# A change to a kernel

A Trainium2 kernel in raw Bass. Each change is traced through the code before it is run; then its result is given, and at the end why.

## The inputs

From the reference program:

~~~python
kernel_name = 'mk_recurrent_d1_jaxref_r8_5a8500'
~~~

The reference program's inputs, by name, type and shape:

~~~text
L0_attn_x: float32 [16, 512, 128]
L0_attn_time_maa_k: float32 [128]
L0_attn_time_maa_v: float32 [128]
L0_attn_time_maa_r: float32 [128]
L0_attn_time_decay: float32 [16]
L0_attn_time_faaaa: float32 [16]
L0_attn_Wr: float32 [128, 128]
L0_attn_br: float32 [128]
L0_attn_Wk: float32 [128, 128]
L0_attn_bk: float32 [128]
L0_attn_Wv: float32 [128, 128]
L0_attn_bv: float32 [128]
L0_attn_Wo: float32 [128, 128]
L0_attn_bo: float32 [128]
L0_ffn_gate_W: float32 [8, 128]
L0_ffn_w1_e: float32 [8, 128, 512]
L0_ffn_w3_e: float32 [8, 128, 512]
L0_ffn_w2_e: float32 [8, 512, 128]
L0_ffn_w1_s: float32 [8, 128, 64]
L0_ffn_w3_s: float32 [8, 128, 64]
L0_ffn_w2_s: float32 [8, 64, 128]
~~~

## The kernel

This version passes the check below. Parts that the changes do not touch are left out, as marked.

~~~python
import itertools
from contextlib import ExitStack
import numpy as np
import concourse.bass as bass
from concourse import mybir
F32, F16, I32 = mybir.dt.float32, mybir.dt.float16, mybir.dt.int32
ALU = mybir.AluOpType
ACT = mybir.ActivationFunctionType
AX = mybir.AxisListType.X
P = 128
HEADS, HD = 16, 8
Q = 64
CH = P // Q
GROUP = 32
GROUPS = P // GROUP
HPG = GROUP // HD
SEQ = 512
TPS = SEQ // P
EXPERTS, WIDTH = 8, 512
FC = WIDTH // P
EW = 3 * WIDTH
# ... lines 22 to 27 stand in the diff
    j, i = p % Q, np.arange(Q)
# ... lines 29 to 36 stand in the diff
        "same": (i[None, :] == j[:, None]) / (SW * SW),
        "step": np.repeat(i[None, :], P, 0),
        "to_end": -(Q - 1 - j[:, None]),
        "rank": np.repeat(EXPERTS - np.arange(EXPERTS)[None, :], P, 0),
        "units": np.repeat(UNIT * np.arange(routed)[None, :], P, 0),
        "ones": np.ones((P, 1)),
        "count": np.repeat(np.arange(max(P, 2 * routed))[None, :], P, 0),
        "token": p[:, None] + 1 + P * np.arange(16)[None, :],
    }
    at, out = 0, []
    for name, a in parts.items():
        a = np.asarray(a, np.float32)
# ... lines 49 to 51 left out
    return np.concatenate(out, 1)
def build(nc, nb, x, decay, per_head, maa, wT, bias, bias_rows, gateT, w1e, w3e, w2e, w1s, w3s, w2s, const, out):
# ... lines 54 to 58 left out
    NG = nb // 4
    NA = TPS * NG
# ... lines 61 to 65 left out
    with ctx:
        def sb(name, shape, dt=F32):
            return ctx.enter_context(nc.sbuf_tensor(name, shape, dt))
        def carve(*regions):
            left = [[r, 0] for r in regions]
            def take(shape, dt=F32):
                n = int(np.prod(shape[1:]))
                words = n if dt != F16 else n // 2
                for r in left:
                    if r[1] + words <= r[0].shape[1]:
                        v = r[0][:, r[1]:r[1] + words]
                        r[1] += words
                        break
                else:
                    raise ValueError("no room")
                if dt != F32:
                    v = v.bitcast(dt)
                names = "abcde"[:len(shape) - 1]
                if len(names) > 1:
                    v = v.rearrange(f"p ({' '.join(names)}) -> p {' '.join(names)}", **dict(zip(names, shape[1:])))
                return v
# ... lines 87 to 91 left out
        sem = Semaphores()
        cst = sb("cst", [P, const.shape[1]])
        def C(name):
            at, n = CONST[name]
            return cst[:, at:at + n]
# ... lines 97 to 100 left out
        FREE_EXPERTS = 3
# ... lines 102 to 107 left out
        take = carve(ffn[:, 0:NT // 2, :].rearrange("p a b -> p (a b)"))
# ... lines 109 to 117 left out
        banks = ctx.enter_context(nc.psum_tensor("banks", [P, 8, 512], F32))
        psum = [banks[:, i, :] for i in range(8)]
# ... lines 120 to 124 left out
        take = carve(hidden[:, :])
# ... lines 126 to 131 left out
        take = carve(ffn[:, NT // 2:, :].rearrange("p a b -> p (a b)"))
# ... lines 133 to 146 left out
        take = carve(*[t[:, :, :].rearrange("p a b -> p (a b)").bitcast(F32) for t in (sxh, sxl)])
# ... lines 148 to 152 left out
        take = carve(srows[:, :, :, :].rearrange("p a b c -> p (a b c)"))
        hot_lane = take([P, NHOT, P], F16)
        take = carve(ybuf[:, :, :, :].rearrange("p a b c -> p (a b c)"))
        hot_block = take([P, NHOT, NBLK], F16)
        take = carve(ybuf[:, :, :, :].rearrange("p a b c -> p (a b c)"))
        base = take([P, 3, NBLK])
        found = take([P, NBLK])
        early = carve(wwords[:, FREE_EXPERTS * EW // 2:EXPERTS * EW // 2])
# ... lines 161 to 163 left out
        eun = early([P, ROUTED, EXPERTS])
# ... lines 165 to 167 left out
        dec = sb("dec", [P, 1])
        hdc = sb("hdc", [P, 2 * HEADS])
# ... lines 170 to 172 left out
        wmat = sb("wmat", [P, HEADS, Q])
        wtmp = early([P, HEADS, Q])
        wk = sb("wk", [P, P])
        wb = sb("wb", [P, Q])
# ... lines 177 to 187 stand in the diff
        brh = early([P, 3 * P], F16)
# ... lines 189 to 197 stand in the diff
        kt32 = take([P, 2, 4, P])
        v32 = take([P, 2, 4, P])
# ... lines 200 to 207 stand in the diff
        gt = take([P, 2, 512])
        res = take([P, 2, 512])
        x_rows = x.rearrange("b (t p) d -> b p t d", p=P)
        x_unit = x.rearrange("(g b) (t p) d -> g t p b d", b=4, p=P)
        out_unit = out.rearrange("(g b) (t p) d -> g t p b d", b=4, p=P)
        block = ctx.enter_context(nc.Block())
        V, A, T, G = nc.vector, nc.scalar, nc.tensor, nc.gpsimd
# ... lines 215 to 222 left out
        def where(u):
            return u // NG, u % NG
        def of_step(j):
            u, c = divmod(j, 2)
# ... lines 227 to 238 left out
        HOT_FIRST, HOT_SLOTS = 2, 2 * 24
# ... lines 240 to 244 left out
        NJ = 2 * NA
        def splits_of(v, h):
            if v >= 3 and (2 * v + h) % 3 != 2:
                n = 3 + sum((2 * w + g) % 3 != 2 for w in range(3, v + 1) for g in range(2) if (w, g) < (v, h))
                if n < 3 * (EXPERTS + 1):
                    return divmod(n, 3)
            return None
        @block.sync
        def sync_program(e):
            def sp_start():
                for b in range(nb):
                    nc.sync.dma_start(rows[:, b * TPS:(b + 1) * TPS, :], x_rows[b]).then_inc(sem[f"x_in{b}"], 16)
# ... lines 257 to 263 stand in the diff
                    nc.sync.dma_start(bro[i:i + 1, :], bias_rows).then_inc(sem["bias_in"], 16)
            def sp_weights(k):
                s, e = k % 2, expert_of(k)
                if k >= 2:
                    nc.sync.wait_ge(sem["w_lo"], 3 * (k - 1))
                w1, w3, w2 = (w1s, w3s, w2s) if e == EXPERTS else (w1e[e], w3e[e], w2e[e])
                for i, w in enumerate((w1, w3, w2)):
                    dst = stage[:, s, i * WIDTH:(i + 1) * WIDTH]
                    if e == EXPERTS and i < 2:
                        w = w.rearrange("n d f -> d n f")
                        dst = dst.rearrange("p (n f) -> p n f", n=8)
                    elif i == 2:
                        w = (w.rearrange("n f d -> (n f) d") if e == EXPERTS else w).rearrange("(c p) d -> p c d", p=P)
                        dst = dst.rearrange("p (c d) -> p c d", d=P)
                    nc.sync.dma_start(dst, w).then_inc(sem[f"w_in{s}"], 16)
# ... lines 279 to 289 left out
            def sp_fetch(u):
# ... lines 291 to 293 left out
                if u >= 2:
                    nc.sync.wait_ge(sem["res"], u - 1)
                nc.sync.dma_start(xin[:, u % 2, :, :], x_unit[g, tt]).then_inc(sem[f"x_again{u % 2}"], 16)
            def sp_end(u):
                tt, g = where(u)
                nc.sync.wait_ge(sem["res"], u + 1)
                nc.sync.dma_start(out_unit[g, tt], res[:, u % 2, :].rearrange("p (b d) -> p b d", b=4)).then_inc(sem[f"stored{u % 2}"], 16)
# ... lines 301 to 322 left out
            for s in range(2):
                e.wait_ge(sem[f"stored{s}"], 16 * len(range(s, NA, 2)))
        @block.gpsimd
        def pool_program(e):
            def pool_prologue():
                for t in (xh, xl):
                    for b in range(nb):
                        G.memset(t[:, b * XS:b * XS + 2], 0.0).then_inc(sem["zero_cols"], 1)
            def pool_norm(b):
                G.wait_ge(sem["shift"], b + 1)
                for t in range(b * TPS + TPS // 2, (b + 1) * TPS):
                    G.tensor_scalar(rows[:, t, :], rows[:, t, :], rstd[:, t:t + 1], shift[:, t:t + 1],
                                         ALU.mult, ALU.add).then_inc(sem["normed_g"], 1)
            def pool_lanes():
                G.wait_ge(sem["lanes"], 3)
                for n in range(NHOTS):
                    t, k = hot_of(n)
                    if n >= NHOT:
                        G.wait_ge(sem["hot_used"], n - NHOT + 1)
                    G.tensor_scalar(hot_lane[:, n % NHOT, :], count16[:, 0:P], lane_f[k][:, t:t + 1],
                                    C("token")[:, t % 16:t % 16 + 1], ALU.is_equal, ALU.mult).then_inc(sem["hot_lane"], 1)
            def pool_sorted(r):
                if r == 0:
                    G.wait_ge(sem["normed_out"], 16 * nb)
                    G.wait_ge(sem["source"], 1)
                if r >= NXB:
                    G.wait_ge(sem["s_flipped"], r - NXB + 1)
                for t in range(TPU):
                    G.indirect_dma_start(srows[:, r % NXB, t, :], None, rows_in,
                                         bass.IndirectOffsetOnAxis(source[:, r * TPU + t:r * TPU + t + 1], 0)
                                         ).then_inc(sem[f"s_in{r % NXB}"], 16)
            def pool_state0():
                G.wait_ge(sem["w_hi"], 3 * (EXPERTS + 1))
                G.wait_ge(sem["w_lo"], 3 * (EXPERTS + 1))
                G.memset(st[0], 0.0).then_inc(sem["ready"], 1)
            def pool_mask(j):
                u, c, g = of_step(j)
                if last_step(j) >= 0:
                    G.wait_ge(sem["state"], last_step(j) + 1)
                if j == 0:
                    G.wait_ge(sem["ready"], 1)
                    G.wait_ge(sem["down"], NU)
                if u >= 2:
                    G.wait_ge(sem["inter"], u - 1)
# ... lines 367 to 372 stand in the diff
                    for i in range(NYB):
                        G.wait_ge(sem[f"y_stored{i}"], 16 * len(range(i, ROUTED, NYB)))
                if u >= 2 and b == 0:
                    G.wait_ge(sem["moe"], 4 * (u - 1))
                t = tile(u, b)
                for k in range(2):
                    G.indirect_dma_start(picked[k][:, u % 2, b, :], None, rows_out,
                                              bass.IndirectOffsetOnAxis(pos[k][:, t:t + 1], 0)).then_inc(sem[f"picked{u % 2}"], 16)
            def pool_add(u):
                G.wait_ge(sem["first_gated"], 4 * (u + 1))
                if u == 0:
                    G.wait_ge(sem["y_out"], SHARED)
                p0 = picked[0][:, u % 2, :, :]
                G.tensor_tensor(p0, p0, of_unit(u, ffn), ALU.add).then_inc(sem["first_added"], 1)
            pool_prologue()
            for b in range(nb):
                pool_norm(b)
            pool_lanes()
# ... lines 391 to 413 stand in the diff
                A.wait_ge(sem["vare"], b + 1)
                A.activation(std[:, b * TPS:(b + 1) * TPS], vare[:, b * TPS:(b + 1) * TPS], ACT.Sqrt).then_inc(sem["std"], 1)
            def act_norm(b):
                A.wait_ge(sem["shift"], b + 1)
                for t in range(b * TPS, b * TPS + TPS // 2):
                    A.activation(rows[:, t, :], rows[:, t, :], ACT.Identity, bias=shift[:, t:t + 1],
                                      scale=rstd[:, t:t + 1]).then_inc(sem["normed_a"], 1)
            def act_flip(b):
                A.wait_ge(sem["flipped"], b + 1)
                A.copy(xh[:, b * XS + 2:(b + 1) * XS], psum[b % 4][:, :]).then_inc(sem["x_hi"], 1)
            def act_split_w(k, part):
# ... lines 425 to 427 left out
                if (e, part) == (FREE_EXPERTS, 0):
                    A.wait_ge(sem["aconst_ready"], 1)
                    A.wait_ge(sem["unit_experts"], 1)
                at = part * WIDTH
                A.mul(wh[:, e * EW + at:e * EW + at + WIDTH], stage[:, s, at:at + WIDTH], SW).then_inc(sem["w_hi"], 1)
            def act_route():
                A.wait_ge(sem["shifted"], 2)
                A.activation(ta[:, :, :], ta[:, :, :], ACT.Exp, scale=1.0 / SW).then_inc(sem["exps"], 1)
                A.activation(pick[:, :], pick[:, :], ACT.Exp, scale=1.0 / SW).then_inc(sem["exps"], 1)
            def act_sorted(v):
                r = v - SHARED
                A.wait_ge(sem["s_flipped"], r + 1)
                A.copy(sxh[:, r % NXB, :], psum[6 + r % 2][:, 0:UNIT]).then_inc(sem["s_hi"], 1)
            def act_up(v, h):
                i = 2 * v + h
                A.wait_ge(sem["up"], i + 1)
                A.activation(sg[:, i % 2, :], psum[2 * (i % 2)][:, :], ACT.Silu, scale=1.0 / SW).then_inc(sem["silu"], 1)
            def act_split(v, h):
                i = 2 * v + h
                A.wait_ge(sem["gated"], i + 1)
                A.copy(guh[:, v % 2, h * 2 * UNIT:(h + 1) * 2 * UNIT], gu[:, i % 2, :]).then_inc(sem["gu_hi"], 1)
            def act_down(v):
                A.wait_ge(sem["down"], v + 1)
                src = psum[4 + v % 2][:, 0:UNIT]
                if not routed(v):
                    A.mul(ffn[:, v * TPU:(v + 1) * TPU, :].rearrange("p t d -> p (t d)"), src,
                               0.5 / 8 / SW / SW).then_inc(sem["y_out"], 1)
                else:
                    r = v - SHARED
                    if r >= NYB:
# ... lines 458 to 464 stand in the diff
                A.wait_ge(sem["rates"], 5)
                A.activation(wmat[:, :, :], wtmp[:, :, :], ACT.Exp, scale=-1.0).then_inc(sem["decays"], 1)
                A.activation(wk[:, :].rearrange("p (h n) -> p h n", n=HD), rep(rates[:, :], HD), ACT.Exp,
                                  scale=C("to_end")).then_inc(sem["decays"], 1)
# ... lines 469 to 475 stand in the diff
                v3 = psum[0].rearrange("p (s c) -> p s c", s=2)
                A.copy(v32[:, u % 2, 2 * i:2 * i + 2, :], v3[:, :, P:2 * P]).then_inc(sem["v32"], 1)
            def act_r(u):
# ... lines 479 to 481 left out
                A.activation(r32[:, u % 2, :], psum[1], ACT.Identity, bias=brs[:, 0:1]).then_inc(sem["r32"], 1)
            def act_mask(u, q):
                A.wait_ge(sem["r32"], u + 1)
# ... lines 485 to 488 left out
                A.mul(rm[:, u % 2, q, :], r32[:, u % 2, :], C("slot")[:, q:q + 1]).then_inc(sem["rmask"], 1)
            def act_k(u):
                A.wait_ge(sem["k_proj"], u + 1)
# ... lines 492 to 497 stand in the diff
                    A.wait_ge(sem["gates"], 2)
                for b in range(4):
                    t = tile(u, b)
                    A.mul(picked[0][:, u % 2, b, :], picked[0][:, u % 2, b, :], gates[0][:, t:t + 1]).then_inc(sem["first_gated"], 1)
            def act_moe(u):
                s = u % 2
                A.wait_ge(sem["moe"], 4 * (u + 1))
                if u >= 2:
                    A.wait_ge(sem["res"], u - 1)
                A.activation(gt[:, s, :], mo[:, s, :, :].rearrange("p b d -> p (b d)"), ACT.Silu).then_inc(sem["moe_silu"], 1)
# ... lines 508 to 520 left out
            for v in range(NU + 1):
                if v == SHARED:
                    act_sorted(v)
                for h in range(2):
# ... lines 525 to 527 left out
                    if h == 0 and routed(v) and v + 1 < NU:
                        act_sorted(v + 1)
                    if splits_of(v, h):
                        act_split_w(*splits_of(v, h))
# ... lines 532 to 551 stand in the diff
                if now:
                    act_moe(u)
        @block.vector
        def dve_program(e):
            def dve_prologue():
                V.wait_ge(sem["const_in"], 16)
                V.tensor_copy(not_before[:, :], C("not_before")).then_inc(sem["tri"], 1)
                V.memset(ones16[:, :], 1.0).then_inc(sem["tri"], 1)
                V.tensor_copy(count16[:, :], C("count")).then_inc(sem["lanes"], 1)
                V.wait_ge(sem["gate_in"], 16)
                V.tensor_scalar(gate32[:, :], gate32[:, :], SW, None, ALU.mult).then_inc(sem["gate_s"], 1)
# ... lines 563 to 565 left out
                V.tensor_tensor(gatel[:, :], gate32[:, :], gateh[:, :], ALU.subtract).then_inc(sem["gate_s"], 1)
# ... lines 567 to 576 left out
            def dve_norm(b):
# ... lines 578 to 581 left out
                V.scalar_tensor_tensor(shift[:, T4], mv[:, T4, 0], -1.0, rstd[:, T4], ALU.mult, ALU.mult).then_inc(sem["shift"], 1)
            def dve_flip(b):
                V.wait_ge(sem["x_hi"], b + 1)
                V.tensor_tensor(xl[:, b * XS + 2:(b + 1) * XS], psum[b % 4][:, :], xh[:, b * XS + 2:(b + 1) * XS],
                                     ALU.subtract).then_inc(sem["x_lo"], 1)
            def dve_split_w(k, part):
# ... lines 588 to 592 left out
                V.scalar_tensor_tensor(wl[:, e * EW + at:e * EW + at + WIDTH], stage[:, s, at:at + WIDTH], SW,
                                            wh[:, e * EW + at:e * EW + at + WIDTH], ALU.mult, ALU.subtract).then_inc(sem["w_lo"], 1)
            routed_step = itertools.count(1)
            def dve_choose():
                rank = C("rank").unsqueeze(1).to_broadcast([P, NT, EXPERTS])
                V.wait_ge(sem["logits"], nb)
                V.tensor_copy(lg[:, :, :], psum[7][:, 0:NT * EXPERTS].rearrange("p (t e) -> p t e", e=EXPERTS)).then_inc(sem["route"], 1)
                V.wait_ge(sem["route"], next(routed_step))
                cur = lg
                for k in range(2):
                    V.tensor_reduce(top[k][:, :], cur[:, :, :], AX, ALU.max).then_inc(sem["route"], 1)
                    V.wait_ge(sem["route"], next(routed_step))
                    V.tensor_tensor(ta[:, :, :], cur[:, :, :], rep(top[k][:, :], EXPERTS), ALU.is_equal).then_inc(sem["route"], 1)
                    V.wait_ge(sem["route"], next(routed_step))
                    V.tensor_tensor(ta[:, :, :], ta[:, :, :], rank, ALU.mult).then_inc(sem["route"], 1)
                    V.wait_ge(sem["route"], next(routed_step))
                    V.tensor_reduce(pick[:, :], ta[:, :, :], AX, ALU.max).then_inc(sem["route"], 1)
                    V.wait_ge(sem["route"], next(routed_step))
                    V.tensor_tensor(oh[k][:, :, :], rep(pick[:, :], EXPERTS), rank, ALU.is_equal).then_inc(sem["route"], 1)
                    V.wait_ge(sem["route"], next(routed_step))
                    if k == 0:
                        V.scalar_tensor_tensor(tb[:, :, :], oh[0][:, :, :], -3e38, lg[:, :, :], ALU.mult, ALU.add).then_inc(sem["route"], 1)
                        V.wait_ge(sem["route"], next(routed_step))
                        cur = tb
                V.tensor_tensor(chosen[:, :, :], oh[0][:, :, :], oh[1][:, :, :], ALU.add).then_inc(sem["route"], 1)
                V.wait_ge(sem["route"], next(routed_step))
                V.tensor_tensor(ta[:, :, :], lg[:, :, :], rep(top[0][:, :], EXPERTS), ALU.subtract).then_inc(sem["shifted"], 1)
                V.tensor_tensor(pick[:, :], top[1][:, :], top[0][:, :], ALU.subtract).then_inc(sem["shifted"], 1)
            def dve_places():
# ... lines 622 to 645 left out
                V.wait_ge(sem["route"], next(routed_step))
                for k in range(2):
                    V.tensor_tensor(tb[:, :, :], posn[:, :, :], oh[k][:, :, :], ALU.mult).then_inc(sem["route"], 1)
                    V.wait_ge(sem["route"], next(routed_step))
                    V.tensor_reduce(posf[:, :], tb[:, :, :], AX, ALU.add).then_inc(sem["route"], 1)
                    V.wait_ge(sem["route"], next(routed_step))
# ... lines 652 to 668 left out
            def dve_source():
                V.wait_ge(sem["hot_used"], NHOTS)
                part = [psum[6 + g // 2][:, g % 2 * NBLK:(g % 2 + 1) * NBLK] for g in range(4)]
                for g in range(1, 4):
                    V.tensor_scalar(base[:, g - 1, :], part[g], 0.0, 16.0 * P * g, ALU.is_gt, ALU.mult).then_inc(sem["sum_step"], 1)
                V.wait_ge(sem["sum_step"], 3)
                V.scalar_tensor_tensor(found[:, :], part[0], -1.0, base[:, 0, :], ALU.add, ALU.add).then_inc(sem["sum_step"], 1)
                for n, more in enumerate((base[:, 1, :], base[:, 2, :], part[1], part[2], part[3])):
                    V.wait_ge(sem["sum_step"], 4 + n)
                    V.tensor_tensor(found[:, :], found[:, :], more, ALU.add).then_inc(sem["sum_step"], 1)
                V.wait_ge(sem["sum_step"], 9)
                V.tensor_scalar(source[:, :], found[:, :], 0.0, None, ALU.max).then_inc(sem["source"], 1)
            def dve_unit_experts():
                V.tensor_tensor(eun[:, :, 1:EXPERTS], rep(C("units")[:, 0:ROUTED], EXPERTS - 1),
                                     rep_mid(begins[:, 1:EXPERTS], ROUTED), ALU.is_ge).then_inc(sem["route"], 1)
                V.wait_ge(sem["route"], next(routed_step))
                V.tensor_reduce(eidf[:, :], eun[:, :, 1:EXPERTS], AX, ALU.add).then_inc(sem["route"], 1)
                V.wait_ge(sem["route"], next(routed_step))
                V.tensor_copy(eid[:, :], eidf[:, :]).then_inc(sem["unit_experts"], 1)
            def dve_gates():
                V.wait_ge(sem["exps"], 2)
                V.tensor_reduce(zsum[:, :], ta[:, :, :], AX, ALU.add).then_inc(sem["route"], 1)
                V.wait_ge(sem["route"], next(routed_step))
                V.reciprocal(zsum[:, :], zsum[:, :]).then_inc(sem["route"], 1)
                V.wait_ge(sem["route"], next(routed_step))
                V.tensor_scalar(gates[0][:, :], zsum[:, :], 0.5, None, ALU.mult).then_inc(sem["gates"], 1)
                V.wait_ge(sem["gates"], 1)
                V.tensor_tensor(gates[1][:, :], pick[:, :], gates[0][:, :], ALU.mult).then_inc(sem["gates"], 1)
            def dve_sorted(v):
                r = v - SHARED
                V.wait_ge(sem["s_hi"], r + 1)
                V.tensor_tensor(sxl[:, r % NXB, :], psum[6 + r % 2][:, 0:UNIT], sxh[:, r % NXB, :],
                                     ALU.subtract).then_inc(sem["s_lo"], 1)
            def dve_up(v, h):
# ... lines 703 to 706 left out
                V.tensor_tensor(gu[:, i % 2, :], sg[:, i % 2, :], psum[2 * (i % 2) + 1][:, :], ALU.mult).then_inc(sem["gated"], 1)
            def dve_split(v, h):
                i = 2 * v + h
                V.wait_ge(sem["gu_hi"], i + 1)
                s = slice(h * 2 * UNIT, (h + 1) * 2 * UNIT)
# ... lines 712 to 718 stand in the diff
                V.wait_ge(sem["rates"], 4)
                V.tensor_scalar(nrate[:, :], rate[:, :], -1.0, None, ALU.mult).then_inc(sem["aconst"], 1)
                V.wait_ge(sem["aconst"], next(const_step))
                V.tensor_tensor(wtmp[:, :, :], rep(rates[:, :], Q), rep_mid(C("gap"), HEADS), ALU.mult).then_inc(sem["rates"], 1)
            def dve_masks():
                V.wait_ge(sem["decays"], 4)
                V.tensor_tensor(wmat[:, :, :], wmat[:, :, :], rep_mid(C("later"), HEADS), ALU.mult).then_inc(sem["aconst"], 1)
                V.wait_ge(sem["aconst"], next(const_step))
                V.tensor_tensor(wtmp[:, :, :], rep(hdc[:, HEADS:2 * HEADS], Q), rep_mid(C("same"), HEADS), ALU.mult).then_inc(sem["aconst"], 1)
                V.wait_ge(sem["aconst"], next(const_step))
                V.tensor_tensor(wmat[:, :, :], wmat[:, :, :], wtmp[:, :, :], ALU.add).then_inc(sem["aconst"], 1)
                V.wait_ge(sem["aconst"], next(const_step))
                V.tensor_scalar(omx[:, :], mx[:, :], -1.0, 1.0, ALU.mult, ALU.add).then_inc(sem["aconst"], 1)
                V.wait_ge(sem["aconst"], next(const_step))
            def dve_proj_weights():
                for i in range(3):
                    V.tensor_scalar(ws32[:, i, :], w32[:, i, :], omx[:, i:i + 1], SW, ALU.mult, ALU.mult).then_inc(sem["aconst"], 1)
# ... lines 736 to 741 stand in the diff
                V.wait_ge(sem["aconst"], next(const_step))
                V.tensor_scalar(brs[:, :], brk[:, :], SW, None, ALU.mult).then_inc(sem["aconst"], 1)
                V.wait_ge(sem["aconst"], next(const_step))
            def dve_bias_rows():
                V.wait_ge(sem["bias_in"], 32)
                V.tensor_scalar(bro[0:2, :], bro[0:2, :], SW, None, ALU.mult).then_inc(sem["aconst"], 1)
                V.wait_ge(sem["aconst"], next(const_step))
                V.tensor_copy(brh[0:2, :], bro[0:2, :]).then_inc(sem["aconst"], 1)
                V.wait_ge(sem["aconst"], next(const_step))
                V.tensor_tensor(brl[0:2, :], bro[0:2, :], brh[0:2, :], ALU.subtract).then_inc(sem["aconst"], 1)
                V.wait_ge(sem["aconst"], next(const_step))
                V.memset(brw[:, :], 0.0).then_inc(sem["aconst"], 1)
                V.wait_ge(sem["aconst"], next(const_step))
                V.tensor_scalar(bro[0:2, :], brh[0:2, :], C("ident")[0:2, 0:1], None, ALU.mult).then_inc(sem["aconst"], 1)
                V.wait_ge(sem["aconst"], next(const_step))
# ... lines 757 to 765 stand in the diff
                V.tensor_tensor(kt32[:, u % 2, 2 * i:2 * i + 2, :], v3[:, :, 0:P], rep_mid(wk[:, :], 2),
# ... lines 767 to 779 stand in the diff
                V.wait_ge(sem["local"], n + 1)
                if n >= 2:
                    V.wait_ge(sem["av"], 2 * (n - 1))
                o = a32[:, p, 2 * half:2 * half + 2, :].rearrange("p g (b d) -> p g b d", b=2)
                a = banks[:, 2 + 2 * half:4 + 2 * half, :].rearrange("p g (b d) -> p g b d", b=2)
                w = wmat[:, 2 * half * HPG:2 * (half + 1) * HPG, :].rearrange("p (g q) i -> p g (q i)", q=HPG)
                V.tensor_tensor(o, a, w.unsqueeze(2).to_broadcast([P, 2, 2, HPG * Q]), ALU.mult).then_inc(sem["a_dec"], 1)
            def dve_select(n):
                u, p = divmod(n, 2)
# ... lines 789 to 802 stand in the diff
                V.tensor_tensor(yint[:, u % 2, :].rearrange("p (a i) -> p a i", i=Q),
                                psum[0].rearrange("p (a i) -> p a i", i=Q),
                                rep_mid(wb[:, :], 4 * CH), ALU.mult).then_inc(sem["yint"], 1)
            def dve_moe(u):
                s = u % 2
                V.wait_ge(sem["first_added"], u + 1)
                if u >= 2:
                    V.wait_ge(sem["moe_silu"], u - 1)
                for b in range(4):
                    t = tile(u, b)
                    V.scalar_tensor_tensor(mo[:, s, b, :], picked[1][:, s, b, :], gates[1][:, t:t + 1], picked[0][:, s, b, :],
                                           ALU.mult, ALU.add).then_inc(sem["moe"], 1)
            def dve_gate(u):
                s = u % 2
                V.wait_ge(sem["s_out"], u + 1)
# ... lines 818 to 824 stand in the diff
                V.wait_ge(sem["s_read"], u + 1)
                V.wait_ge(sem[f"x_again{s}"], 16 * (u // 2 + 1))
                V.tensor_tensor(res[:, s, :], res[:, s, :], xin[:, s, :, :].rearrange("p b d -> p (b d)"),
                                ALU.add).then_inc(sem["res"], 1)
# ... lines 829 to 842 left out
            for v in range(NU):
                if v == SHARED:
                    dve_sorted(v)
                for h in range(2):
# ... lines 847 to 858 left out
                    slot = 2 * (v - HOT_FIRST) + h
                    for n in hots(slot):
                        dve_blocks(n)
                    if slot == HOT_SLOTS + 2:
                        dve_source()
            for u in range(-1, NA + 1):
                now, more = 0 <= u < NA, u + 1 < NA
# ... lines 866 to 889 stand in the diff
        @block.tensor
        def pe_program(e):
            expert_at = {}
            def cols(t, g, shift):
# ... lines 894 to 897 left out
            def pe_flip(b):
# ... lines 899 to 902 left out
                for t in range(TPS):
                    i = T.transpose(psum[b % 4][:, t * P:(t + 1) * P], rows[:, b * TPS + t, :], C("ident"))
# ... lines 905 to 916 left out
            def pe_route():
# ... lines 918 to 921 left out
                T.matmul(psum[7][:, 0:NT * EXPERTS], ones16[:, :], m, start=True, stop=True).then_inc(sem["counts"], 1)
# ... lines 923 to 978 left out
            def pe_down(v):
# ... lines 980 to 982 left out
                for c in range(FC):
                    a, b = weights(v, 2, c)
                    for t in range(TPU):
                        o = psum[4 + v % 2][:, t * P:(t + 1) * P]
                        s = slice(c * UNIT + t * P, c * UNIT + (t + 1) * P)
# ... lines 988 to 992 left out
            def channels(u, proj):
                tt, g = where(u)
                i = 0
                for shift in range(2):
                    mh, ml = cols(xh, g, shift)(tt), cols(xl, g, shift)(tt)
                    for a, m in ((wph, mh), (wph, ml), (wpl, mh)):
                        j = T.matmul(psum[1], a[:, 3 * shift + proj, :], m, start=(i == 0), stop=(i == 5))
                        i += 1
                return j
            def pe_r(u):
                if u == 0:
                    T.wait_ge(sem["gated"], 2 * NU - 1)
# ... lines 1005 to 1011 stand in the diff
            def pe_k(u):
                T.wait_ge(sem["r32"], u + 1)
                channels(u, 1).then_inc(sem["k_proj"], 1)
            def pe_kv(u, i):
                tt, g = where(u)
                if i == 0:
                    if u >= 1:
                        T.wait_ge(sem["yint"], u)
                else:
                    T.wait_ge(sem["kdec"], 2 * u + 1)
                    T.wait_ge(sem["v32"], 2 * u + 1)
                for s in range(2):
                    b = 2 * i + s
                    o = psum[0][:, s * 256:(s + 1) * 256]
                    T.matmul(o, f2[:, :], brw[:, 0:256], start=True, stop=False)
                    n = 0
                    for shift in range(2):
                        ch, cl = cols(xh, g, shift)(tt)[:, b, :], cols(xl, g, shift)(tt)[:, b, :]
                        for a, m in ((ch, wph), (ch, wpl), (cl, wph)):
                            j = T.matmul(o, a, m[:, 3 * shift + 1:3 * shift + 3, :].rearrange("p a d -> p (a d)"),
                                         start=False, stop=(n == 5))
                            n += 1
                j.then_inc(sem["kv"], 1)
# ... lines 1035 to 1058 stand in the diff
                s = u % 2
                T.wait_ge(sem["rmask"], HPG * (u + 1))
                T.wait_ge(sem["k32"], u + 1)
# ... lines 1062 to 1066 left out
                for b in range(2):
                    for c in range(CH):
                        X = slice((2 * p + b) * P + c * Q, (2 * p + b) * P + (c + 1) * Q)
                        for g in range(GROUPS):
                            R = slice(g * GROUP, (g + 1) * GROUP)
                            k = T.matmul(psum[2 + g][c * Q:(c + 1) * Q, b * HPG * Q:(b + 1) * HPG * Q],
                                         k32[R, s, X], rm[R, s, :, X], start=True, stop=True)
                k.then_inc(sem["local"], 1)
            def pe_av(n):
                u, p = divmod(n, 2)
                s = u % 2
                T.wait_ge(sem["v32"], 2 * u + 2)
# ... lines 1079 to 1081 left out
                else:
                    T.wait_ge(sem["ysel"], HPG * n)
                for half in range(2):
                    if half == 1:
                        T.wait_ge(sem["av"], 2 * n + 1)
                    for m in range(GROUPS):
                        M = slice(m * GROUP, (m + 1) * GROUP)
                        for c in range(CH):
                            b = c ^ half
                            R = slice(c * Q, (c + 1) * Q)
                            k = T.matmul(psum[6 + b][M, c * HPG * Q:(c + 1) * HPG * Q], v32[R, s, 2 * p + b, M],
# ... lines 1093 to 1104 stand in the diff
                    pe_flip(b - 2)
                if b >= 3:
                    pe_gate(b - 3)
            pe_route()
            for v in range(NU + 1):
# ... lines 1110 to 1119 left out
                if v == NU:
                    pe_r(0)
                if v > 0:
                    pe_down(v - 1)
            for u in range(-1, NA + 1):
# ... lines 1125 to 1143 stand in the diff
                    pe_inter(u + 1)
def kernel(**inputs):
    import concourse.bacc as bacc
    from concourse.bass_utils import run_bass_kernel_spmd
    a = {k[3:]: np.asarray(v) for k, v in inputs.items()}
    x = np.ascontiguousarray(a["attn_x"])
    nb = x.shape[0]
    arrays = {
        "x": x,
        "decay": np.repeat(a["attn_time_decay"], HD)[:, None],
        "per_head": np.broadcast_to(np.concatenate([a["attn_time_decay"], a["attn_time_faaaa"]]), (P, 2 * HEADS)),
        "maa": np.stack([a["attn_time_maa_r"], a["attn_time_maa_k"], a["attn_time_maa_v"]], 1),
        "wT": np.stack([a["attn_Wr"].T, a["attn_Wk"].T, a["attn_Wv"].T, a["attn_Wo"].T], 1),
        "bias": np.stack([a["attn_br"], a["attn_bk"]], 1),
        "bias_rows": np.concatenate([a["attn_bk"], a["attn_bv"], a["attn_bo"]])[None, :],
# ... lines 1159 to 1170 left out
~~~

## The check

Each version is built for the chip and then run in the instruction-level simulator with its race detector on. The run must end, and the outputs must be finite and agree with the reference within bounds. A version can fail by a data race, a semaphore race, a deadlock, NaN or inf, wrong values, a read of memory that it has not written, or a refusal by the build. The simulator fills memory that was never written with NaN and refuses most reads of bytes that still belong to an earlier tile.

## Change 1, to the kernel above

~~~diff
--- before.py
+++ after.py
@@ -22,6 +22,7 @@
 UNIT = 256
 XS = SEQ + 2
 SW = 2.0 ** 8
+SY = 2.0 ** 6
 CONST = {}
 def constants(routed):
     p = np.arange(P)
@@ -29,8 +30,9 @@
     parts = {
         "ident": np.eye(P),
         "not_before": -(p[:, None] >= p[None, :]).astype(np.float32),
-        "head": (p[:, None] // HD == p[None, :] // HD) / (SW * SW),
+        "head": (p[:, None] % GROUP // HD == np.arange(GROUP)[None, :] // HD) / (SW * SW),
         "first2": np.repeat(p[:, None] < 2, P, 1),
+        "slot_y": ((p[:, None] // HD) % HPG == np.arange(HPG)[None, :]) * (SY / SW),
         "slot": (p[:, None] // HD) % HPG == np.arange(HPG)[None, :],
         "gap": np.maximum(i[None, :] - j[:, None] - 1, 0),
         "later": (i[None, :] > j[:, None]) / (SW * SW),
@@ -177,11 +179,10 @@
         ws = sb("ws", [P, 1])
         mx = sb("mx", [P, 3])
         omx = sb("omx", [P, 3])
-        w32 = early([P, 3, P])
-        wo = sb("wo", [P, P])
-        ws32 = early([P, 6, P])
-        wph = sb("wph", [P, 6, P], F16)
-        wpl = sb("wpl", [P, 6, P], F16)
+        w32 = early([P, 4, P])
+        ws32 = early([P, 7, P])
+        wph = sb("wph", [P, 7, P], F16)
+        wpl = sb("wpl", [P, 7, P], F16)
         brk = sb("brk", [P, 2])
         brs = sb("brs", [P, 2])
         bro = early([P, 3 * P])
@@ -189,9 +190,10 @@
         brl = early([P, 3 * P], F16)
         brw = sb("brw", [P, 3 * P], F16)
         f2 = sb("f2", [P, P], F16)
+        f2y = sb("f2y", [P, P], F16)
         take = carve(stage[:, :, :].rearrange("p a b -> p (a b)"), wwords[:, :], hidden[:, :],
                      rows[:, :, :].rearrange("p a b -> p (a b)"))
-        first_state = take([P, NG, 512])
+        first_state = take([P, NG, 4 * GROUP])
         r32 = take([P, 2, 512])
         rm = take([P, 2, HPG, 512])
         k32 = take([P, 2, 512])
@@ -200,8 +202,10 @@
         a32 = take([P, 2, GROUPS, 2 * HPG * Q])
         yint = take([P, 2, 512])
         y32 = take([P, 2, 512])
-        st = [first_state, take([P, NG, 512])]
-        sm = take([P, 4, 512])
+        yh = take([P, 2, 512], F16)
+        yl = take([P, 2, 512], F16)
+        st = [first_state, take([P, NG, 4 * GROUP])]
+        sm = take([P, 4, 4 * GROUP])
         picked = [take([P, 2, 4, P]) for k in range(2)]
         xin = take([P, 2, 4, P])
         mo = take([P, 2, 4, P])
@@ -257,7 +261,7 @@
                     if b == 0:
                         nc.sync.dma_start(cst[:, :], const).then_inc(sem["const_in"], 16)
                         nc.sync.dma_start(gate32[:, :], gateT).then_inc(sem["gate_in"], 16)
-                        for dst, src in ((dec, decay), (hdc, per_head), (mx, maa), (w32, wT[:, 0:3, :]), (wo, wT[:, 3, :]), (brk, bias)):
+                        for dst, src in ((dec, decay), (hdc, per_head), (mx, maa), (w32, wT), (brk, bias)):
                             nc.sync.dma_start(dst[:], src).then_inc(sem["small_in"], 16)
             def sp_bias():
                 for i in range(2):
@@ -367,6 +371,11 @@
                 G.tensor_tensor(sm[:, j % 4, :].rearrange("p (b d) -> p b d", b=4),
                                 st[c][:, g, :].rearrange("p (b d) -> p b d", b=4),
                                 rep_mid(C("head"), 4), ALU.mult).then_inc(sem["masked"], 1)
+            def pool_low(n):
+                u, p = divmod(n, 2)
+                X = slice(2 * p * P, 2 * (p + 1) * P)
+                G.wait_ge(sem["y_hi"], n + 1)
+                G.tensor_tensor(yl[:, u % 2, X], y32[:, u % 2, X], yh[:, u % 2, X], ALU.subtract).then_inc(sem["y_lo"], 1)
             def pool_fetch(u, b):
                 if u == 0 and b == 0:
                     G.wait_ge(sem["down"], NU)
@@ -391,23 +400,28 @@
             for r in range(ROUTED):
                 pool_sorted(r)
             pool_state0()
-            for u in range(-1, NA):
-                now, more = u >= 0, u + 1 < NA
+            for u in range(-1, NA + 1):
+                now, more = 0 <= u < NA, u + 1 < NA
                 if u < 0:
                     pool_mask(0)
+                if u >= 1:
+                    pool_low(2 * u - 1)
                 if more:
                     pool_fetch(u + 1, 0)
-                    pool_fetch(u + 1, 1)
                 if u < 0:
                     pool_mask(1)
                 if now:
                     pool_add(u)
                 if more:
+                    pool_fetch(u + 1, 1)
+                if now:
+                    pool_low(2 * u)
+                if more:
                     pool_fetch(u + 1, 2)
-                    pool_fetch(u + 1, 3)
                     if now:
                         pool_mask(2 * u + 2)
                         pool_mask(2 * u + 3)
+                    pool_fetch(u + 1, 3)
         @block.scalar
         def act_program(e):
             def act_std(b):
@@ -458,7 +472,7 @@
                         A.wait_ge(sem[f"y_stored{r % NYB}"], 16 * (r // NYB))
                     A.mul(ybuf[:, r % NYB, :, :].rearrange("p t d -> p (t d)"), src, 1.0 / SW / SW).then_inc(sem["y_out"], 1)
             def act_rates():
-                A.wait_ge(sem["small_in"], 96)
+                A.wait_ge(sem["small_in"], 80)
                 A.activation(rate[:, :], dec[:, :], ACT.Exp).then_inc(sem["rates"], 1)
                 A.activation(rates[:, :], hdc[:, 0:HEADS], ACT.Exp).then_inc(sem["rates"], 1)
             def act_decays():
@@ -469,7 +483,7 @@
                 A.activation(wb[:, :], C("step"), ACT.Exp, scale=nrate[:, :]).then_inc(sem["decays"], 1)
                 A.activation(ws[:, :], rate[:, :], ACT.Exp, scale=-float(Q)).then_inc(sem["decays"], 1)
             def act_v(u, i):
-                A.wait_ge(sem["kdec"], 2 * u + i + 1)
+                A.wait_ge(sem["kv"], 2 * u + i + 1)
                 if u >= 2 and i == 0:
                     A.wait_ge(sem["upd"], 2 * (u - 1))
                     A.wait_ge(sem["av"], 4 * (u - 1))
@@ -492,6 +506,13 @@
                 if u >= 2:
                     A.wait_ge(sem["local"], 2 * (u - 1))
                 A.activation(k32[:, u % 2, :], psum[1], ACT.Identity, bias=brs[:, 1:2]).then_inc(sem["k32"], 1)
+            def act_high(n):
+                u, p = divmod(n, 2)
+                X = slice(2 * p * P, 2 * (p + 1) * P)
+                A.wait_ge(sem["ysel"], HPG * (n + 1))
+                if u >= 2 and p == 0:
+                    A.wait_ge(sem["s_out"], u - 1)
+                A.copy(yh[:, u % 2, X], y32[:, u % 2, X]).then_inc(sem["y_hi"], 1)
             def act_gated(u):
                 A.wait_ge(sem[f"picked{u % 2}"], 16 * 8 * (u // 2 + 1))
                 if u == 0:
@@ -532,20 +553,23 @@
                     act_split(v, h)
                 if v > 0:
                     act_down(v - 1)
-            for u in range(-1, NA):
-                now, more = u >= 0, u + 1 < NA
+            for u in range(-1, NA + 1):
+                now, more = 0 <= u < NA, u + 1 < NA
+                if u >= 1:
+                    act_high(2 * u - 1)
                 if u < 0:
                     act_r(0)
                 if more:
                     act_v(u + 1, 0)
+                if now:
+                    act_gated(u)
+                    act_high(2 * u)
+                if more:
+                    act_v(u + 1, 1)
                     if now:
                         act_r(u + 1)
                     act_mask(u + 1, 0)
                     act_mask(u + 1, 1)
-                if now:
-                    act_gated(u)
-                if more:
-                    act_v(u + 1, 1)
                     act_k(u + 1)
                     act_mask(u + 1, 2)
                     act_mask(u + 1, 3)
@@ -712,7 +736,7 @@
                 V.tensor_tensor(gul[:, v % 2, s], gu[:, i % 2, :], guh[:, v % 2, s], ALU.subtract).then_inc(sem["gu_lo"], 1)
             const_step = itertools.count(1)
             def dve_decay_rates():
-                V.wait_ge(sem["small_in"], 96)
+                V.wait_ge(sem["small_in"], 80)
                 V.wait_ge(sem["rates"], 2)
                 V.tensor_scalar(rate[:, :], rate[:, :], 200.0, None, ALU.min).then_inc(sem["rates"], 1)
                 V.tensor_scalar(rates[:, :], rates[:, :], 200.0, None, ALU.min).then_inc(sem["rates"], 1)
@@ -736,6 +760,8 @@
                     V.wait_ge(sem["aconst"], next(const_step))
                     V.tensor_scalar(ws32[:, 3 + i, :], w32[:, i, :], mx[:, i:i + 1], SW, ALU.mult, ALU.mult).then_inc(sem["aconst"], 1)
                     V.wait_ge(sem["aconst"], next(const_step))
+                V.tensor_scalar(ws32[:, 6, :], w32[:, 3, :], SW, None, ALU.mult).then_inc(sem["aconst"], 1)
+                V.wait_ge(sem["aconst"], next(const_step))
                 V.tensor_copy(wph[:, :, :], ws32[:, :, :]).then_inc(sem["aconst"], 1)
                 V.wait_ge(sem["aconst"], next(const_step))
                 V.tensor_tensor(wpl[:, :, :], ws32[:, :, :], wph[:, :, :], ALU.subtract).then_inc(sem["aconst"], 1)
@@ -757,9 +783,13 @@
                 V.scalar_tensor_tensor(brw[0:2, :], brl[0:2, :], C("ident")[0:2, 1:2], bro[0:2, :],
                                             ALU.mult, ALU.add).then_inc(sem["aconst"], 1)
                 V.wait_ge(sem["aconst"], next(const_step))
-                V.tensor_copy(f2[:, :], C("first2")).then_inc(sem["aconst_ready"], 1)
+                V.tensor_copy(f2[:, :], C("first2")).then_inc(sem["aconst"], 1)
+                V.wait_ge(sem["aconst"], next(const_step))
+                V.tensor_scalar(f2y[:, :], C("first2"), SY, None, ALU.mult).then_inc(sem["aconst"], 1)
+                V.wait_ge(sem["aconst"], next(const_step))
+                V.tensor_scalar(wb[:, :], wb[:, :], SY / SW, None, ALU.mult).then_inc(sem["aconst_ready"], 1)
             def dve_kdec(u, i):
-                V.wait_ge(sem["kv"], 2 * u + i + 1)
+                V.wait_ge(sem["v32"], 2 * u + i + 1)
                 if u >= 2 and i == 0:
                     V.wait_ge(sem["upd"], 2 * (u - 1))
                 v3 = psum[0].rearrange("p (s c) -> p s c", s=2)
@@ -767,13 +797,13 @@
                                 ALU.mult).then_inc(sem["kdec"], 1)
             def dve_state(j):
                 u, c, g = of_step(j)
-                V.wait_ge(sem["upd"], j + 1)
+                V.wait_ge(sem["upd"], 2 * (u + 1))
                 if j == 0:
                     V.wait_ge(sem["ready"], 1)
                 if last_step(j) >= 0:
                     V.wait_ge(sem["state"], last_step(j) + 1)
                     V.wait_ge(sem["masked"], last_step(j) + 1)
-                V.scalar_tensor_tensor(st[1 - c][:, g, :], st[c][:, g, :], ws[:, 0:1], psum[c],
+                V.scalar_tensor_tensor(st[1 - c][:, g, :], st[c][:, g, :], ws[:, 0:1], psum[0][:, c * P:(c + 1) * P],
                                        ALU.mult, ALU.add).then_inc(sem["state"], 1)
             def dve_decay(n, half):
                 p = n % 2
@@ -789,14 +819,14 @@
                 V.wait_ge(sem["av"], 2 * n + 2)
                 V.wait_ge(sem["yint"], u + 1)
                 if u >= 2 and p == 0:
-                    V.wait_ge(sem["s_out"], u - 1)
+                    V.wait_ge(sem["y_lo"], 2 * (u - 1))
                 def pair(a):
                     return a[:, u % 2, 2 * p * P:2 * (p + 1) * P].rearrange("p (a i) -> p a i", i=Q)
                 for q in range(HPG):
                     if q > 0:
                         V.wait_ge(sem["ysel"], HPG * n + q)
                     y = banks[:, 6:8, :].rearrange("p b (c q i) -> p (b c) q i", c=CH, q=HPG)[:, :, q, :]
-                    V.scalar_tensor_tensor(pair(y32), y, C("slot")[:, q:q + 1], pair(y32 if q else yint),
+                    V.scalar_tensor_tensor(pair(y32), y, C("slot_y")[:, q:q + 1], pair(y32 if q else yint),
                                            ALU.mult, ALU.add).then_inc(sem["ysel"], 1)
             def dve_inter(u):
                 V.wait_ge(sem["inter"], u + 1)
@@ -818,7 +848,7 @@
                 V.wait_ge(sem["moe_silu"], u + 1)
                 if u >= 2:
                     V.wait_ge(sem[f"stored{s}"], 16 * (u // 2))
-                V.scalar_tensor_tensor(res[:, s, :], psum[1], 1.0 / SW, gt[:, s, :],
+                V.scalar_tensor_tensor(res[:, s, :], psum[1], 1.0 / SY / SW, gt[:, s, :],
                                        ALU.mult, ALU.mult).then_inc(sem["s_read"], 1)
             def dve_end(u):
                 s = u % 2
@@ -866,24 +896,23 @@
                 if now:
                     dve_decay(2 * u, 0)
                     dve_decay(2 * u, 1)
+                if more:
+                    dve_kdec(u + 1, 0)
                 if u >= 1:
                     dve_gate(u - 1)
-                if more:
-                    dve_kdec(u + 1, 0)
+                    dve_end(u - 1)
                 if now:
                     dve_select(2 * u)
+                if more:
+                    dve_kdec(u + 1, 1)
+                if now:
                     dve_decay(2 * u + 1, 0)
                     dve_decay(2 * u + 1, 1)
-                if more:
-                    dve_kdec(u + 1, 1)
-                if u >= 1:
-                    dve_end(u - 1)
-                if now:
-                    dve_moe(u)
                 if more:
                     dve_state(2 * u + 2)
                     dve_state(2 * u + 3)
                 if now:
+                    dve_moe(u)
                     dve_select(2 * u + 1)
                 if more:
                     dve_inter(u + 1)
@@ -1005,7 +1034,7 @@
                     T.wait_ge(sem["zero_cols"], 2 * nb)
                     T.wait_ge(sem["aconst_ready"], 1)
                 elif u == 1:
-                    T.wait_ge(sem["state"], 2)
+                    T.wait_ge(sem["k32"], 1)
                 else:
                     T.wait_ge(sem["s_read"], u - 1)
                 channels(u, 0).then_inc(sem["r_proj"], 1)
@@ -1035,24 +1064,28 @@
             def pe_update(u):
                 T.wait_ge(sem["kdec"], 2 * u + 2)
                 T.wait_ge(sem["v32"], 2 * u + 2)
-                T.wait_ge(sem["k32"], u + 1)
-                for b in range(4):
-                    for c in range(CH):
-                        R = slice(c * Q, (c + 1) * Q)
-                        k = T.matmul(psum[c][:, b * P:(b + 1) * P], kt32[R, u % 2, b, :], v32[R, u % 2, b, :],
-                                     start=True, stop=True)
-                        if b == 3:
-                            k.then_inc(sem["upd"], 1)
+                for c in range(CH):
+                    R = slice(c * Q, (c + 1) * Q)
+                    if c == 1:
+                        T.wait_ge(sem["upd"], 2 * u + 1)
+                    for b in range(4):
+                        for g in range(GROUPS):
+                            M = slice(g * GROUP, (g + 1) * GROUP)
+                            k = T.matmul(psum[0][M, c * P + b * GROUP:c * P + (b + 1) * GROUP], kt32[R, u % 2, b, M],
+                                         v32[R, u % 2, b, M], start=True, stop=True)
+                    k.then_inc(sem["upd"], 1)
             def pe_inter(u):
-                T.wait_ge(sem["state"], 2 * u + 1)
+                T.wait_ge(sem["state"], 2 * u + 2)
                 T.wait_ge(sem["r32"], u + 1)
                 for c in range(CH):
                     j = 2 * u + c
                     T.wait_ge(sem["masked"], j + 1)
                     for b in range(4):
                         X = slice(b * P + c * Q, b * P + (c + 1) * Q)
-                        k = T.matmul(psum[0][:, X], sm[:, j % 4, b * P:(b + 1) * P], r32[:, u % 2, X],
-                                     start=True, stop=True)
+                        for g in range(GROUPS):
+                            R = slice(g * GROUP, (g + 1) * GROUP)
+                            k = T.matmul(psum[0][R, X], sm[R, j % 4, b * GROUP:(b + 1) * GROUP], r32[R, u % 2, X],
+                                         start=True, stop=True)
                 k.then_inc(sem["inter"], 1)
             def pe_local(n):
                 u, p = divmod(n, 2)
@@ -1093,12 +1126,16 @@
                                          a32[R, n % 2, m, b * HPG * Q:(b + 1) * HPG * Q], start=True, stop=True)
                     k.then_inc(sem["av"], 1)
             def pe_out(u):
-                T.wait_ge(sem["ysel"], 2 * HPG * (u + 1))
-                T.wait_ge(sem["state"], 2 * min(u + 2, NA))
+                T.wait_ge(sem["y_lo"], 2 * (u + 1))
+                T.wait_ge(sem["k32"], min(u + 2, NA))
+                s = u % 2
                 for b in range(4):
                     o = psum[1][:, b * P:(b + 1) * P]
-                    T.matmul(o, f2[:, :], brw[:, 2 * P:3 * P], start=True, stop=False)
-                    k = T.matmul(o, y32[:, u % 2, b * P:(b + 1) * P], wo[:, :], start=False, stop=True)
+                    X = slice(b * P, (b + 1) * P)
+                    T.matmul(o, f2y[:, :], brw[:, 2 * P:3 * P], start=True, stop=False)
+                    T.matmul(o, yh[:, s, X], wph[:, 6, :], start=False, stop=False)
+                    T.matmul(o, yh[:, s, X], wpl[:, 6, :], start=False, stop=False)
+                    k = T.matmul(o, yl[:, s, X], wph[:, 6, :], start=False, stop=True)
                 k.then_inc(sem["s_out"], 1)
             for b in range(nb + 3):
                 if 2 <= b < nb + 2:
@@ -1125,19 +1162,19 @@
                 now, more = 0 <= u < NA, u + 1 < NA
                 if now:
                     pe_local(2 * u)
+                if more:
+                    pe_kv(u + 1, 0)
                 if u >= 1:
                     pe_out(u - 1)
-                if more:
-                    pe_kv(u + 1, 0)
-                    if now:
-                        pe_r(u + 1)
                 if now:
                     pe_av(2 * u)
                     pe_local(2 * u + 1)
                 if more:
                     pe_kv(u + 1, 1)
+                    if now:
+                        pe_r(u + 1)
+                    pe_update(u + 1)
                     pe_k(u + 1)
-                    pe_update(u + 1)
                 if now:
                     pe_av(2 * u + 1)
                 if more:
~~~

### Trace

1. The hunks, in order.
- Constants: `SY = 64`; "head" narrows from 128 to 32 columns; "slot_y" (4 columns) is new.
- Buffers: `w32` 3→4, `ws32` 6→7, `wph`/`wpl` 6→7; `wo` dropped; `f2y`, `yh`, `yl` new; `st`, `sm` shrink from 512 to 128 columns.
- SP: five small DMAs, waits 96→80.
- Pool: `pool_low`, a new loop order, one more trip.
- ACT: `act_v` waits `kv`; `act_high` is new; loop reordered.
- DVE: `ws32[:, 6]`, `f2y`, scaled `wb`; `dve_kdec` waits `v32`; `dve_state` reads `psum[0]`; select and gate rescaled; loop reordered.
- PE: `pe_r(1)` waits `k32`; update and inter tiled by group; `pe_out` in fp16; loop reordered.

2. Small loads. The tuple is dec, hdc, mx, w32, brk: 5 × 16 = 80, matching both changed waits. `w32` is [P,4,P] and `wT` stacks four matrices on axis 1, so the shapes agree. `ws32[:, 6]` is `w32[:, 3]` × SW, written and waited on through `aconst` before the copy to `wph` and the subtraction for `wpl`. `channels` and `pe_kv` index at most 3+2 = 5, so slot 6 stays separate.

3. Space. Permanent growth is `f2y` at 64 words; `wo` returns 128 while `wph`/`wpl` add 128; constants lose 96 and gain 4. The net is minus 28 words. In `early`, `w32` and `ws32` add 256 words. The region holds 5 × 768 = 3840 words; `wtmp` 1024, `w32` 512, `ws32` 896, `bro` 384, `brh` and `brl` 192 each give 3200, plus `eun`. The tiles on lines 161-163 and 165-167 are left out, so the total cannot be formed.

4. Do the carved tiles land on live bytes? `stage` has 2 × 1536 = 3072 words. `first_state` is NG × 128; with NG = 4 it takes 512, `r32` 1024, `k32` 1024, and `yh` 512 fills it. `rm` and most others go to `wwords`. `stage` must be dead: `pool_state0` waits `w_hi` and `w_lo` at 3·(EXPERTS+1) before it writes `first_state`, and for the other tiles `pe_r(0)` waits `gated` at 2·NU−1, late in DVE order after the weight splits. `sm`, wherever it lands, is written after `G.wait_ge(sem["down"], NU)`. `kt32`, `v32` and `st[1]` follow `pe_kv(0, .)` or `pe_update(0)`, which follow the last `pe_down` on PE. MATMULs complete in program order by the Trainium skill's TensorE page. `picked` has its own `down` wait. The first-use guards for `xin` and `rm` are left out.

5. Scales. `kt32` and `v32` each carry SW, the state SW², "head" divides by SW², and `r32` carries SW, so inter gives SW·y. `wb` × SY/SW makes it SY·y. The local path gives SW·y, and `slot_y` makes it SY·y. Output is SY × SW from `yh`·`wph[:,6]`; bias is `f2y` (SY) times `brw` (SW). Gate divides by SY and SW. All agree. The three products drop only low×low, which is small.

6. Is `wb` scaled after ACT writes it? `dve_masks` waits `decays` 4, covering wmat, wk, wb, ws. The call order is left out, but `dve_masks` likely runs before `dve_bias_rows`, which scales `wb`. Scaling ends with `aconst_ready`, which `pe_r(0)` awaits, and `dve_inter` follows PE through `inter`. `f2` and `f2y` are waited for before that increment.

7. Head mask. Partition p keeps column d when p%32//8 == d//8. `pe_update` writes quadrant M from `kt32[R, ., b, M]` and `v32[R, ., b, M]`, so state row k holds only its group's 32 value channels. That covers each 8-wide head. `pool_mask` splits 128 columns as 4 × 32, matching "head". `pe_inter` contracts R with 32 columns and writes R: K=32, M=32, N=64, with legal starts 0/32/64/96.

8. PE row tiles into one bank. In `pe_update`, c=0 uses rows 0-63 and c=1 rows 64-127, both into `psum[0]` on the same quadrants. The wait `upd` ≥ 2u+1 lies between them, attached to the last c=0 matmul: at u=0 it is 1, at u=5 it is 11. In `pe_inter`, four row tiles write `psum[0]` with no wait. Could they collide? Row tile g always writes quadrant g, for both c. The Trainium skill's PSUM page measures the row-tile fault in one bank × quadrant; it also quotes a vendor guide that forbids different row tiles in one bank at a time. By the measured rule these are disjoint; by the broader one a risk remains.

9. `psum[0]` chain. `pe_kv(u,0)` waits `yint` u; ACT reads after `kv`; DVE reads after `v32`; `pe_kv(u,1)` waits both; `pe_update` waits `kdec` and `v32` at 2u+2. `dve_state` waits `upd` 2(u+1), so it never reads while c=1 is being written. `pe_inter` waits `state` 2u+2, so both halves have been read. `dve_inter` then raises `yint`.

10. `psum[1]` chain. Trip u=0: `pe_r(1)` waits `k32` 1. Trip u=1: `pe_out(0)` waits `k32` 2, the evacuation of `pe_k(1)`; `pe_r(2)` waits `s_read` 1. Middle trip u=5: `pe_out(4)` waits `k32` 6 and `pe_r(6)` waits `s_read` 5. Last: `pe_out(NA-1)` waits `k32` NA and `y_lo` 2NA. Was `pe_out(NA-2)` read? `dve_end(NA-2)` waits its `s_read` before the selects whose `ysel` leads to `y_hi` and `y_lo`. It closes.

11. New y buffers. `act_high(n)` waits `ysel` 4(n+1), all four passes. `pool_low(n)` waits `y_hi` n+1, reads `y32` and `yh`, and writes `yl`; all are SBUF, legal for GpSimd. `pe_out(u)` waits `y_lo` 2(u+1), which carries both `yh` halves. Reuse at u=2: select waits `y_lo` 2, so unit 0's `y32` is free; `act_high(4)` waits `s_out` 1, so `yh` is free, and `yl` follows through `y_hi`.

12. Deadlock, trip u=-1. PE: kv(0,0), kv(0,1), update, k, inter. ACT: r, v0, v1, masks 0 and 1, k, masks 2 and 3. DVE: kdec0, kdec1, state 0, 1, inter. Pool: mask0, mask1 after state 0. State 1 needs only `masked` 1, so no cycle.

13. Trip u. ACT's high(2u-1) uses last trip's select; v(u+1,0) needs kv(u+1,0), which PE issues before out(u-1). DVE kdec, gate(u-1), end and select(2u) need s_out and av(2u); neither needs ACT's later work. ACT high(2u) then v(u+1,1) release kdec and update. `pe_r(u+1)` needs the gate already passed. Pool add, low(2u) and mask(2u+2) precede mask(2u+3), which awaits state(2u+2); DVE state(2u+3) needs only mask(2u+2). `dve_moe` needs the earlier add. Fetch(u+1,0) needs moe 4u from the prior trip.

14. Last trip u=NA. ACT runs high(2NA-1), Pool low(2NA-1), PE out(NA-1), DVE gate and end. Every wait has its increment, and SP still sees NA `res` increments.

15. Weighing. No printed line gives a certain fault. The riskiest new access is `pe_inter` writing `psum[0]` from four row tiles, closed by using the same R for input rows and output partitions. The other exposures are the unseen `early` tiles and first-use guards. The forecast is a pass.

Verdict before the run: it passes the check (chance of passing: 75 in 100).

### Result

The version passed the check. It also gave the right result on a Trainium2 chip.

## Why change 1 passed

A near version failed with a data race:

~~~text
PsumBankConflict: PSUM bank conflict (core 0): DVE READ(banks) and the earlier PE WRITE(banks) both use PSUM bank 0, partitions 0-31, and nothing orders them: the earlier instruction is PE instruction #5531 and engine DVE is only synchronized with PE instructions through #5522.
Prior Instruction I-23901 :  PE Matmult out=[dt.float32@banks_set+192:[[4096, 32], [1, 32]]] in=[dt.float32@wwords_set+890112:[[13824, 64], [1, 32]], dt.float32@wwords_set+889088:[[13824, 64], [1, 32]]] start_tensor_calc=True stop_tensor_calc=True tile_size=(64, 32) tile_position=(64, 0) 
[cut]
~~~

From that version to this one:

~~~diff
--- before.py
+++ after.py
@@ -798,5 +798,5 @@
             def dve_state(j):
                 u, c, g = of_step(j)
-                V.wait_ge(sem["upd"], j + 1)
+                V.wait_ge(sem["upd"], 2 * (u + 1))
                 if j == 0:
                     V.wait_ge(sem["ready"], 1)
~~~

The easiest place to break is bank 0 in the update. The old code gave each chunk its own bank, `psum[c]`, so `V.wait_ge(sem["upd"], j + 1)` let DVE read one bank while PE filled the other. The change puts both chunks in one bank: PE writes `psum[0][M, c * P + b * GROUP:...]` and `dve_state` reads `psum[0][:, c * P:(c + 1) * P]`. The columns are disjoint, but bank and quadrants are shared. The Trainium skill's PSUM page says ordering must go by bank × quadrant, not address; the message applies the same rule.

`V.wait_ge(sem["upd"], 2 * (u + 1))` holds DVE until both chunks are written. After that, `pe_inter` waits `state` 2u+2 before writing bank 0 again.

The near version kept `j + 1`. Its message names a DVE read against a PE write at `tile_position=(64, 0)`, offset 192 = 128 + 64: c=1, b=2, g=0. That is the ninth matmul of c=1. Counting from #5522 as the last c=0 matmul gives #5531, so DVE knew only of chunk 0 (likely the first `dve_state` of a unit; the message does not print the DVE instruction).

Between the PE row tiles, the wait `upd` ≥ 2u+1 separates c=0 from c=1. The near version was not run on a chip.

The trace in hindsight. The forecast was right. Step 9 decided it: "`dve_state` waits `upd` 2(u+1), so it never reads while c=1 is being written". That is the line the near version lacks. Step 15 ranks `pe_inter` as the riskiest access, while the near run's conflict lies between `pe_update` and `dve_state`. Step 8's doubt about four row tiles sharing bank 0 in distinct quadrants did no harm in either run of this version; that is no general proof. Step 3's unfinished `early` total is settled by the build. Step 4 assumed NG = 4, and steps 4, 12 and 13 lean on left-out lines such as the `rm` and `xin` guards and `last_step`.

To carry over. When a change packs results from separate PSUM banks into column ranges of one bank, check that each reader waits for every write to that bank and quadrant that does not itself wait for the reader, not only for the writes to its own columns.
